# A change to a kernel

A Trainium2 kernel in raw Bass. Each change is traced through the code before it is run; then its result is given, and at the end why.

## The inputs

The reference program's inputs, by name, type and shape:

~~~text
x: float32 [2, 2048, 512]
ctx_1024: float32 [2, 154, 512]
itok_BxS2_4_31999: int32 [2, 154]
ctxb_2048x64: float32 [2, 154, 64]
mask_BxS2_ik0: int32 [2, 154]
L0_xattn_A: float32 [64, 64]
L0_xattn_Bmat: float32 [512, 64]
L0_xattn_Cmat: float32 [64, 512]
L0_xattn_W_in: float32 [512, 512]
L0_xattn_b_in: float32 [512]
L0_xattn_W_qkv: float32 [1536, 512]
L0_xattn_b_qkv: float32 [1536]
L0_xattn_W_o: float32 [512, 512]
L0_xattn_b_o: float32 [512]
L0_xattn_W_prog: float32 [512, 64]
L0_xattn_b_prog: float32 [512]
L0_xattn_g1: float32 [512]
L0_xattn_beta1: float32 [512]
L0_xattn_g2: float32 [512]
L0_xattn_beta2: float32 [512]
L1_xattn_Wq: float32 [512, 1024]
L1_xattn_bq: float32 [1024]
L1_xattn_Wk: float32 [512, 1024]
L1_xattn_bk: float32 [1024]
L1_xattn_Wv: float32 [512, 1024]
L1_xattn_bv: float32 [1024]
L1_xattn_Wo: float32 [1024, 512]
L1_xattn_bo: float32 [512]
L1_xattn_gamma: float32 [512]
L1_xattn_beta: float32 [512]
~~~

## The kernel

This version passes the check below. Parts that the changes do not touch are left out, as marked.

~~~python
from collections import Counter
from contextlib import ExitStack
import concourse.bass as bass
from concourse import mybir
F32 = mybir.dt.float32
F32R = mybir.dt.float32r
I32 = mybir.dt.int32
ALU = mybir.AluOpType
ACT = mybir.ActivationFunctionType
AX_X = mybir.AxisListType.X
P = 128
D = 512
KC = D // P
BATCH, SEQ = 2, 2048
TOKENS = BATCH * SEQ
BLOCK = 512
TILES = BLOCK // P
NBLK = TOKENS // BLOCK
BLK_PER_BATCH = SEQ // BLOCK
SLOTS = 2 * TILES
KEYS = 154
MAIN = P
REM = KEYS - MAIN
GAP = 32
CW = 2 * MAIN + 2 * GAP
HD = 64
PAIRW = 2 * KEYS
SECOND = MAIN + GAP
PW = SECOND + KEYS
STATE = 64
EPS = 1e-5
SCALE = 1.0 / 8.0
MASKED = 3.0e38
NO_KEY = 2.0e38
CHUNK = 16
CHUNKS = SEQ // CHUNK
ROUNDS = 2
SETTLED = 2.0 ** -18
def load_row(row):
    return row.rearrange("(a n) -> a n", a=1).broadcast_to([P, row.shape[0]])
PREV, CUR, NEXT = -1, 0, 1
def layer0_items(first=False, last=False):
    out = []
    a = lambda *x: out.append(x)
    steps = TILES * KC
    q_at = {8: 0, 10: 1, 12: 2, 14: 3}
    for g in range(steps):
        t, u = divmod(g, KC)
        tail = (CUR, t - 1) if t else (PREV, TILES - 1)
        has_tail = t > 0 or not first
        if g == 0 and not last:
            for j in range(TILES - 1):
                a("LD", NEXT, j)
        if g + 1 < steps:
            a("S", CUR, g + 1)
        elif not last:
            a("S", NEXT, 0)
        if not last:
            if g < TILES - 1:
                a("LN", NEXT, g)
            if g == 5:
                a("LN", NEXT, TILES - 1)
            if g == 2:
                a("XT", NEXT, 1)
            if g == 6:
                a("XT", NEXT, 3)
            if g in q_at:
                a("Q", NEXT, q_at[g])
        if has_tail and u == 1:
            a("WO", *tail)
        if has_tail and u == 3:
            a("YT", *tail)
        a("PT", CUR, g)
        if has_tail and u == 0:
            a("OT", *tail)
        if not last:
            if g == 1:
                a("XT", NEXT, 0)
            if g == 3:
                a("XT", NEXT, 2)
        a("PV", CUR, g)
        if u == 3:
            a("ON", CUR, t)
        if has_tail and u == 3:
            a("U", *tail)
            a("ST", *tail)
        if g == 3 and not last:
            a("LD", NEXT, TILES - 1)
    return out
def layer0_start():
    out = [("LD", NEXT, j) for j in range(TILES)]
    for j in range(TILES):
        out += [("LN", NEXT, j), ("XT", NEXT, j)]
    return out + [("Q", NEXT, c) for c in range(KC)] + [("S", NEXT, 0)]
def layer0_end():
    return [(k, CUR, TILES - 1) for k in ("OT", "WO", "YT", "U", "ST")]
def layer1_items(first=False, last=False):
    out = []
    a = lambda *x: out.append(x)
    pairs = 2 * KC
    steps = TILES * pairs
    ss_at, xt_at = {2: 0, 3: 1, 6: 2, 10: 3}, {4: 0, 7: 1, 8: 2, 11: 3}
    q_at = {g: c for c, g in enumerate((12, 14, 15, 18, 20, 22, 26, 28))}
    for g in range(steps):
        t, u = divmod(g, pairs)
        tail = (CUR, t - 1) if t else (PREV, TILES - 1)
        has_tail = t > 0 or not first
        if g == 0 and not last:
            for j in range(TILES - 1):
                a("LD", NEXT, j)
        if g + 1 < steps:
            a("S", CUR, g + 1)
        elif not last:
            a("S", NEXT, 0)
        if not last:
            if g in ss_at:
                a("SS", NEXT, ss_at[g])
            if g in xt_at:
                a("XT", NEXT, xt_at[g])
            if g in q_at:
                a("Q", NEXT, q_at[g])
        if u == 5:
            a("WO", CUR, 2 * t)
        if has_tail and u == 1:
            a("WO", tail[0], 2 * tail[1] + 1)
        a("PT", CUR, g)
        if u == 4:
            a("OT", CUR, 2 * t)
        if has_tail and u == 0:
            a("OT", tail[0], 2 * tail[1] + 1)
        a("PV", CUR, g)
        if u % KC == 3:
            a("ON", CUR, g // KC)
        if has_tail and u == 5:
            a("ST", *tail)
        if g == 5 and not last:
            a("LD", NEXT, TILES - 1)
    return out
def layer1_start():
    out = [("LD", NEXT, j) for j in range(TILES)]
    for j in range(TILES):
        out += [("SS", NEXT, j), ("XT", NEXT, j)]
    return out + [("Q", NEXT, c) for c in range(2 * KC)] + [("S", NEXT, 0)]
def layer1_end():
    return [("OT", CUR, 2 * TILES - 1), ("WO", CUR, 2 * TILES - 1), ("ST", CUR, TILES - 1)]
ALSO = {"SS": ("T",), "XT": ("T", "split"), "OT": ("T", "split"), "YT": ("T", "split"),
        "Q": ("G",), "U": ("G", "cat_read"), "WO": ("cat_read",)}
def counted(items, par):
    n = Counter()
    for kind, rel, idx in items:
        n[kind] += 1
        n.update(ALSO.get(kind, ()))
        if kind in ("LD", "ST"):
            n[kind, TILES * ((par + rel) % 2) + idx] += 1
    return n
class Item:
    def __init__(self, kind, blk, par, idx, seen, per=None, trip=0):
        self.kind, self.blk, self.par, self.idx = kind, blk, par, idx
        self.seen, self.per, self.trip = Counter(seen), per or {}, trip
    def done(self, x):
        return self.seen[x] + (self.per[x] * self.trip if self.per.get(x) else 0)
    def side(self, x):
        assert self.per.get(x, 0) % 2 == 0
        return self.seen[x] % 2
    @property
    def batch(self):
        return self.blk // BLK_PER_BATCH
    @property
    def tile(self):
        return self.blk * TILES + self.idx
    @property
    def slot(self):
        return TILES * self.par + self.idx
def walk(eng, start, items, end):
    base = Counter()
    def straight(some, n, par):
        for kind, rel, idx in some:
            yield Item(kind, n + rel, (par + rel) % 2, idx, base)
            base.update(counted([(kind, rel, idx)], par))
    yield from straight(start, -1, 1)
    yield from straight(items(first=True), 0, 0)
    body = items()
    trips = (NBLK - 2) // 2
    per = counted(body, 1) + counted(body, 0)
    with eng.Fori(0, trips, 1) as i:
        seen = Counter(base)
        for half in range(2):
            n, par = 2 * i + (1 + half), (1 + half) % 2
            for kind, rel, idx in body:
                yield Item(kind, n + rel, (par + rel) % 2, idx, seen, per, i)
                seen.update(counted([(kind, rel, idx)], par))
    for x in per:
        base[x] += per[x] * trips
    yield from straight(items(last=True), NBLK - 1, (NBLK - 1) % 2)
    yield from straight(end, NBLK - 1, (NBLK - 1) % 2)
def after(eng, sem, value):
    if isinstance(value, int) and value <= 0:
        return
    eng.wait_ge(sem, value)
class Chain:
    def __init__(self, eng, sem):
        self.eng, self.sem, self.n = eng, sem, 0
    def then(self, ins):
        self.n += 1
        ins.then_inc(self.sem, 1)
        self.eng.wait_ge(self.sem, self.n)
def product(nc, out, stationary, moving, start, stop):
    (sh, sl), (mh, ml) = stationary, moving
    nc.tensor.matmul(out, sh, mh, start=start, stop=False)
    nc.tensor.matmul(out, sh, ml, start=False, stop=False)
    return nc.tensor.matmul(out, sl, mh, start=False, stop=stop)
def build(nc, a, y_dram):
    scratch = nc.dram_tensor("x1_dram", (TOKENS, D), F32, kind="Internal").ap()
    with ExitStack() as ctx:
        sb, sem = makers(nc, ctx)
        keep = dict(
# ... lines 217 to 220 left out
            bank=[ctx.enter_context(nc.psum_tensor(f"bank{i}", [P, 512], F32)) for i in range(8)],
# ... lines 222 to 246 left out
def makers(nc, ctx):
    sb = lambda name, shape, dt: ctx.enter_context(nc.sbuf_tensor(name, shape, dt))
    sem = lambda name: ctx.enter_context(nc.semaphore(name))
    return sb, sem
def attention_tensors(sb, tag, pairs):
    width = pairs * P
    return dict(
        pairs=pairs,
# ... lines 255 to 262 left out
def evacuate_keys(nc, bank, l, u, bias):
    for e, (main, rem) in enumerate(((0, MAIN), (KEYS + REM, KEYS))):
        rows = slice(HD * e, HD * e + HD)
        nc.scalar.activation(l["kbd"][rows, :, u, main:main + MAIN],
                             bank[rows, 0:2 * MAIN].rearrange("p (b k) -> p b k", b=BATCH),
                             ACT.Identity, bias=bias[rows])
        last = nc.scalar.activation(l["kbd"][rows, :, u, rem:rem + REM],
                                    bank[rows, 2 * MAIN:CW].rearrange("p (b k) -> p b k", b=BATCH)[:, :, 0:REM],
                                    ACT.Identity, bias=bias[rows])
    return last
def evacuate_values(nc, bank, l, group, col):
    if group < BATCH:
        return nc.scalar.activation(l["vm"][:, group, col:col + D], bank[:], ACT.Copy)
    first = col // P
    for b in range(BATCH):
        for e in range(2):
            src = bank[GAP * b:GAP * b + REM, :].rearrange("p (u e d) -> p u e d", e=2, d=HD)[:, :, e, :]
            last = nc.scalar.activation(l["vr"][GAP * e:GAP * e + REM, b, first:first + D // P,
                                                HD * e:HD * e + HD], src, ACT.Copy)
    return last
def context_columns(group):
    return slice(group * MAIN, group * MAIN + (MAIN if group < BATCH else 2 * GAP))
def context_transposes(nc, bank, src, group, ident):
    w = MAIN if group < BATCH else 2 * GAP
    for k in range(KC):
        last = nc.tensor.transpose(bank[:, w * k:w * k + w], src[0:w, group, P * k:P * k + P], ident[0:w, 0:w])
    return last
def split_weight(nc, dve, l_pair, src, done):
    high, low = l_pair
    nc.vector.tensor_copy(high, src).then_inc(done[0], 1)
    done[1] += 1
    dve.wait_ge(done[0], done[1])
    nc.vector.tensor_tensor(low, src, high.bitcast(F32), ALU.subtract).then_inc(done[0], 1)
    done[1] += 1
def prepare_layer0(nc, ctx, sem, a, keep, l0):
    sb, _ = makers(nc, ctx)
    bank, ident = keep["bank"], keep["ident"]
    NQKV = 3 * KC
# ... lines 301 to 311 left out
    stats, mv = sb("ctx_stats", [P, 3, 6], F32), sb("ctx_mv", [P, 3, 2], F32)
    half, rstd = sb("ctx_minus_half", [P, 3], F32), sb("ctx_rstd", [P, 3], F32)
# ... lines 314 to 335 left out
    SMALL = 16 * 14
    block = ctx.enter_context(nc.Block())
    @block.sync
    def _(sp):
        sp.wait_ge(padded, 1)
        for b in range(BATCH):
            sp.dma_start(cx[:, b, :], a["ctx"][b, 0:MAIN, :]).then_inc(ctx_in, 16)
            sp.dma_start(cx[GAP * b:GAP * b + REM, 2, :], a["ctx"][b, MAIN:KEYS, :]).then_inc(ctx_in, 16)
        sp.dma_start(g1[:], load_row(a["g1"])).then_inc(row_in, 16)
        sp.dma_start(b1[:], load_row(a["beta1"])).then_inc(row_in, 16)
        wqkv = a["W_qkv"].rearrange("(m r p) n -> m p r n", p=P, r=KC)
        for m in (1, 2, 0):
            sp.dma_start(nat[:, KC * m:KC * m + KC, :], wqkv[m]).then_inc(w_in[m], 16)
        sp.dma_start(nat[:, NQKV:, :], a["W_o"].rearrange("(r p) n -> p r n", p=P)).then_inc(w_in[3], 16)
# ... lines 350 to 366 left out
        for n, (kind, i) in enumerate(jobs):
# ... lines 368 to 399 left out
    def _(pool):
        nc.gpsimd.memset(cx[0:2 * GAP, 2, :], 0.0).then_inc(padded, 1)
        nc.gpsimd.memset(bm[:], 0.0).then_inc(padded, 1)
        nc.gpsimd.memset(ppr[:], 0.0).then_inc(padded, 1)
        nc.gpsimd.memset(ident[:], 0.0).then_inc(pool_step, 1)
        nc.gpsimd.memset(half[:], -0.5).then_inc(pool_step, 1)
        pool.wait_ge(pool_step, 2)
        nc.gpsimd.affine_select(out=ident[:], in_=ident[:], compare_op=ALU.not_equal, fill=1.0, base=0,
                                pattern=[[-1, P]], channel_multiplier=1).then_inc(consts, 1)
        nc.gpsimd.memset(ones[:], 1.0).then_inc(consts, 1)
        nc.gpsimd.memset(l0["kbd"][:], 0.0).then_inc(zeroed, 1)
        nc.gpsimd.memset(l0["vr"][:], 0.0).then_inc(zeroed, 1)
        pool.wait_ge(ctx_stats, 1)
        nc.gpsimd.tensor_tensor(rstd[:], mv[:, :, 1], half[:], ALU.pow).then_inc(pool_step, 1)
        pool.wait_ge(pool_step, 3)
        for g in range(3):
            w = MAIN if g < BATCH else 2 * GAP
            nc.gpsimd.tensor_scalar(cxn[0:w, g, :], cx[0:w, g, :], mv[0:w, g, 0:1], rstd[0:w, g:g + 1],
                                    ALU.subtract, ALU.mult).then_inc(ctx_normed, 1)
        pool.wait_ge(ctx_normed, 3)
        nc.gpsimd.memset(keep["hu"][0:STATE, :, :], 0.0).then_inc(pool_step, 1)
        pool.wait_ge(pool_step, 4)
        nc.gpsimd.memset(keep["hu"][STATE:P, :, 0:1], 0.0)
    @block.vector
    def _(dve):
        step = Chain(dve, dve_step)
        step.then(nc.vector.memset(mv[:], 1.0))
        dve.wait_ge(ctx_in, 64)
        for g in range(3):
            w = MAIN if g < BATCH else 2 * GAP
            step.then(nc.vector.bn_stats(stats[0:w, g, :], cx[0:w, g, :]))
            step.then(nc.vector.bn_aggr(mv[0:w, g, :], stats[0:w, g, :]))
        nc.vector.tensor_scalar(mv[:, :, 1], mv[:, :, 1], EPS, None, ALU.add).then_inc(ctx_stats, 1)
        dve.wait_ge(row_in, 32)
        for r in rows_order:
            dve.wait_ge(w_in[r // KC], 16)
            step.then(nc.vector.tensor_tensor_reduce(out=product_out[:], in0=nat[:, r, :], in1=b1[:], scale=1.0,
                                                     scalar=0.0, op0=ALU.mult, op1=ALU.add,
                                                     accum_out=wb[:, r:r + 1]))
            nc.vector.tensor_tensor(nat[:, r, :], nat[:, r, :], g1[:], ALU.mult).then_inc(scaled, 1)
            if r == NQKV - 1:
                dve.wait_ge(small_in, SMALL)
                nc.vector.tensor_tensor(wbias[:, KC:], bqkv[:, KC:], wb[:, KC:], ALU.add).then_inc(biases, 1)
        step.then(nc.vector.tensor_tensor(wbias[:, 0:KC], bqkv[:, 0:KC], wb[:, 0:KC], ALU.add))
        nc.vector.tensor_scalar(l0["nbq"][:], wbias[:, 0:KC], -SCALE, None, ALU.mult)
        dve.wait_ge(consts, 2)
        dve.wait_ge(biases, 1)
        for k in range(KC):
            nc.vector.tensor_scalar(vb_wide[:, k, :], ones[:], wbias[:, 2 * KC + k:2 * KC + k + 1], None,
                                    ALU.mult).then_inc(vb_ready, 1)
        done = [split, 0]
        dve.wait_ge(drained, after_job["wT", KC - 1])
        split_weight(nc, dve, [w[:] for w in l0["wq"]], wt[:, 0], done)
        dve.wait_ge(drained, after_job["wT", NQKV + KC - 1])
        split_weight(nc, dve, [w[:] for w in l0["wo"]], wt[:, 3], done)
        dve.wait_ge(drained, after_job["mean", 0])
        for b in range(BATCH):
            nc.vector.tensor_scalar(mean_wide[:, b, :], ones[0:64, :], mean[:, b:b + 1], None,
                                    ALU.mult).then_inc(mean_ready, 1)
        dve.wait_ge(drained, after_job["wu", 0])
        for c in range(KC):
            ins = nc.vector.tensor_scalar(wug[:, c, :], wur[:, c, :], g2[:, c:c + 1], None, ALU.mult)
            step.then(ins)
        split_weight(nc, dve, [w[:] for w in l0["wu"]], wug[:], done)
        for b in range(BATCH):
            dve.wait_ge(drained, after_job["mod", b])
            nc.vector.tensor_tensor(l0["mod"][:, b, :], l0["mod"][:, b, :], bp[:], ALU.add)
        dve.wait_ge(drained, after_job["bo", 0])
        nc.vector.tensor_tensor(l0["bo"][:], l0["bo"][:], vbo[:], ALU.add)
# ... lines 469 to 471 left out
        for n, (kind, i) in enumerate(jobs):
# ... lines 473 to 526 left out
def scan_and_prepare_layer1(nc, ctx, sem, a, keep, l1):
    sb, _ = makers(nc, ctx)
    bank, ident, hu, aa = keep["bank"], keep["ident"], keep["hu"], keep["aa"]
    U = l1["pairs"]
    W = U * P
# ... lines 532 to 549 left out
    SMALL = 16 * (4 + 7)
    SCAN_STEPS = ROUNDS * CHUNK
    before = hu[:, :, 0:SEQ].rearrange("p b (c s) -> p b c s", s=CHUNK)
# ... lines 553 to 555 left out
    def _(sp):
        sp.dma_start(stq[:], a["Wq"].rearrange("(k p) n -> p k n", p=P)).then_inc(wq_in, 16)
        sp.dma_start(sto[:], a["Wo"].rearrange("(k p) n -> p k n", p=P)).then_inc(wo_in, 16)
        sp.wait_ge(padded, 1)
        for b in range(BATCH):
            sp.dma_start(cx[:, b, :], a["ctx"][b, 0:MAIN, :]).then_inc(small_in, 16)
            sp.dma_start(cx[GAP * b:GAP * b + REM, 2, :], a["ctx"][b, MAIN:KEYS, :]).then_inc(small_in, 16)
        sp.dma_start(stk[:], a["Wk"].rearrange("(k p) n -> p k n", p=P)).then_inc(wk_in, 16)
        for b in range(BATCH):
            sp.dma_start(mask_in[:, b, :], load_row(a["mask"][b])).then_inc(small_in, 16)
        sp.dma_start(bk[:], a["bk"].rearrange("(c p) -> p c", p=P), allow_slow_non_contiguous=True).then_inc(small_in, 16)
        sp.dma_start(bv[:], a["bv"].rearrange("(c p) -> p c", p=P), allow_slow_non_contiguous=True).then_inc(small_in, 16)
        sp.dma_start(l1["nbq"][:], a["bq"].rearrange("(c p) -> p c", p=P), allow_slow_non_contiguous=True).then_inc(small_in, 16)
        sp.dma_start(l1["bo"][:], load_row(a["bo"])).then_inc(small_in, 16)
        sp.dma_start(l1["gamma"][:], load_row(a["gamma"])).then_inc(small_in, 16)
        sp.wait_ge(split, 2)
        sp.dma_start(stq[:], a["Wv"].rearrange("(k p) n -> p k n", p=P)).then_inc(wv_in, 16)
        sp.dma_start(l1["beta"][:], load_row(a["beta"])).then_inc(wv_in, 16)
        sp.wait_ge(wv_in, 32)
    @block.gpsimd
    def _(pool):
        nc.gpsimd.memset(cx[0:2 * GAP, 2, :], 0.0).then_inc(padded, 1)
        nc.gpsimd.memset(ones[:], 1.0).then_inc(consts, 1)
        nc.gpsimd.memset(l1["kbd"][:], 0.0).then_inc(zeroed, 1)
        nc.gpsimd.memset(l1["vr"][:], 0.0).then_inc(zeroed, 1)
    @block.tensor
    def _(pe):
        def scan_step(t, s):
            for b in range(BATCH):
                pe.wait_ge(h_ready, BATCH * s + b + 1)
                nc.tensor.matmul(bank[b][0:STATE, 0:CHUNKS], aa[:], before[:, b, :, bass.ds(t, 1)],
                                 start=True, stop=True).then_inc(z_ready, 1)
# ... lines 588 to 591 left out
        pe.wait_ge(goods_ready, 1)
        nc.tensor.matmul(bank[2][0:1, 0:1], good[:], ones[0:STATE, 0:1], start=True, stop=True).then_inc(goods_summed, 1)
        pe.wait_ge(flag_ready, 1)
        unsettled = pe.value_load(flag[0:1, 0:1], min_val=0, max_val=1)
# ... lines 596 to 599 left out
        for n, (kind, i) in enumerate(jobs):
# ... lines 601 to 628 left out
    def _(act):
        def scan_step(t, s):
            for b in range(BATCH):
                act.wait_ge(z_ready, BATCH * s + b + 1)
                nc.scalar.activation(state[0:STATE, b, :, bass.ds(t, 1)], bank[b][0:STATE, 0:CHUNKS].unsqueeze(2),
                                     ACT.Silu).then_inc(h_ready, 1)
        act.sem_inc(h_ready, BATCH)
        for r in range(ROUNDS):
            with act.Fori(0, CHUNK - 1, 1) as t:
                scan_step(t, t + r * CHUNK)
            if r == ROUNDS - 1:
                act.wait_ge(ends_kept, 1)
            scan_step(CHUNK - 1, CHUNK - 1 + r * CHUNK)
        act.wait_ge(flag_ready, 1)
        unsettled = act.value_load(flag[0:1, 0:1], min_val=0, max_val=1)
        with act.If(unsettled > 0):
            with act.Fori(0, CHUNKS - ROUNDS, 1) as r:
                with act.Fori(0, CHUNK, 1) as t:
                    scan_step(t, r * CHUNK + t + SCAN_STEPS)
        for n, (kind, i) in enumerate(jobs):
            act.wait_ge(filled, n + 1)
            x = bank[n % 8]
            if kind == "ctxT":
                cols = context_columns(i)
                w = cols.stop - cols.start
                last = nc.scalar.activation(ct[:, :, cols], x[:, 0:KC * w].rearrange("p (k c) -> p k c", k=KC), ACT.Copy)
            elif kind == "keys":
                if i == 0:
                    act.wait_ge(small_in, SMALL)
                    act.wait_ge(zeroed, 2)
                last = evacuate_keys(nc, x, l1, i, bk[:, i:i + 1])
            elif kind == "values":
                last = evacuate_values(nc, x, l1, i[0], D * i[1])
            elif kind == "bo":
                last = nc.scalar.activation(vbo[:], x[:], ACT.Copy)
            last.then_inc(drained, 1)
    @block.vector
    def _(dve):
        step = Chain(dve, dve_step)
        done = [split, 0]
        dve.wait_ge(wq_in, 16)
        split_weight(nc, dve, [w[:] for w in l1["wq"]], stq[:], done)
        dve.wait_ge(h_ready, BATCH + BATCH * (ROUNDS - 1) * CHUNK)
        nc.vector.tensor_copy(ends[:], state[0:STATE, :, :, CHUNK - 1]).then_inc(ends_kept, 1)
        dve.wait_ge(wo_in, 16)
        split_weight(nc, dve, [w[:] for w in l1["wo"]], sto[:], done)
        dve.wait_ge(small_in, SMALL)
        step.then(nc.vector.tensor_scalar(l1["nbq"][:], l1["nbq"][:], -SCALE, None, ALU.mult))
        for h, (dst, src, n) in enumerate(((0, 0, KEYS), (REM, 0, MAIN), (0, MAIN, REM))):
            nc.vector.tensor_scalar(l1["mask"][:, :, min(h, 1), dst:dst + n], mask_in[:, :, src:src + n], 0, MASKED,
                                    ALU.is_equal, ALU.mult)
        dve.wait_ge(h_ready, BATCH + BATCH * SCAN_STEPS)
        dve.wait_ge(ends_kept, 1)
        now = state[0:STATE, :, :, CHUNK - 1]
        step.then(nc.vector.tensor_tensor(diff[:], now, ends[:], ALU.subtract))
        step.then(nc.vector.tensor_tensor(diff[:], diff[:], diff[:], ALU.mult))
        step.then(nc.vector.tensor_tensor(ends[:], now, now, ALU.mult))
        step.then(nc.vector.tensor_reduce(limit[:], ends[:].rearrange("p b c -> p (b c)"), AX_X, ALU.max))
        step.then(nc.vector.tensor_scalar(limit[:], limit[:], SETTLED * SETTLED, None, ALU.mult))
        step.then(nc.vector.tensor_scalar(diff[:], diff[:], limit[:], None, ALU.is_le))
        nc.vector.tensor_reduce(good[:], diff[:].rearrange("p b c -> p (b c)"), AX_X, ALU.add).then_inc(goods_ready, 1)
        dve.wait_ge(goods_summed, 1)
        nc.vector.tensor_scalar(flag[:], bank[2][0:1, 0:1], float(STATE * BATCH * CHUNKS) - 0.5, None,
                                ALU.is_lt).then_inc(flag_ready, 1)
        dve.wait_ge(consts, 1)
        for k in range(U):
            after(dve, wide_used, k - 3)
            nc.vector.tensor_scalar(bv_wide[:, k % 4, :], ones[:], bv[:, k:k + 1], None, ALU.mult).then_inc(wide_ready, 1)
        dve.wait_ge(drained, after_job["bo", 0])
        nc.vector.tensor_tensor(l1["bo"][:], l1["bo"][:], vbo[:], ALU.add)
def run_layer(nc, ctx, sem, layer, keep, l, src_dram, dst_dram):
    sb, _ = makers(nc, ctx)
    name = lambda x: f"{x}_l{layer}"
    U = l["pairs"]
    hu, cc, ident = keep["hu"], keep["cc"], keep["ident"]
    ring = sb(name("ring"), [P, SLOTS, D], F32)
# ... lines 705 to 711 left out
    sums = sb(name("sums"), [P, 2, 2 * KC], F32)
    inv = sb(name("inv"), [P, 2 * KC], F32)
    half = sb(name("minus_half"), [P, 1], F32)
    rstd = sb(name("rstd"), [P, 2], F32)
    stats, mv = sb(name("stats"), [P, 2, 6], F32), sb(name("mv"), [P, 2, 2], F32)
    if layer == 0:
        xn = sb(name("xn"), [P, 2, D], F32)
        yn = sb(name("yn"), [P, D], F32)
# ... lines 720 to 722 left out
    S, PT, O, T, G, W = keep["bank"][0:2], keep["bank"][2], keep["bank"][3], keep["bank"][4], keep["bank"][5:7], keep["bank"][7]
# ... lines 724 to 728 left out
        "probs_ready", "pt_filled", "pt_drained", "pv_done", "inverses", "heads_ready", "cat_used",
        "W_drained", "out_step", "out_stats", "out_rstd", "out_normed", "out_pool", "out_ready", "mask_ready",
        "passed_dve", "passed_pool")}
    plan = dict(
        start=layer0_start() if layer == 0 else layer1_start(),
        items=layer0_items if layer == 0 else layer1_items,
        end=layer0_end() if layer == 0 else layer1_end(),
    )
    rows = lambda it: bass.ds(it.tile * P, P)
    hu_flat = hu[:].rearrange("p b s -> p (b s)")
    hu_cols = lambda it: bass.ds(it.tile * P + it.batch + 1, P)
# ... lines 740 to 742 left out
    block = ctx.enter_context(nc.Block())
    @block.sync
    def _(sp):
        for it in walk(sp, **plan):
            if it.kind == "LD":
                stored = it.done(("ST", it.slot))
                if not isinstance(stored, int) or stored:
                    sp.wait_ge(slot_out[it.slot], 16 * stored)
                sp.dma_start(ring[:, it.slot, :], src_dram[rows(it), :]).then_inc(slot_in[it.slot], 16)
            elif it.kind == "ST":
                sp.wait_ge(s["out_ready"], it.done("ST") + 1)
                sp.dma_start(dst_dram[rows(it), :], ring[:, it.slot, :]).then_inc(slot_out[it.slot], 16)
        for i in range(SLOTS):
            sp.wait_ge(slot_out[i], 16 * (NBLK // 2))
    @block.tensor
    def _(pe):
        def transposes(it, chunk):
            after(pe, s["T_drained"], it.done("T"))
            for k in range(KC):
                last = nc.tensor.transpose(T[:, P * k:P * k + P], chunk(k), ident[:])
            last.then_inc(s["T_filled"], 1)
        for it in walk(pe, **plan):
            if it.kind == "SS":
                pe.wait_ge(s["hs_ready"], it.done("SS") + 1)
                after(pe, s["T_drained"], it.done("T"))
                nc.tensor.matmul(T[:], hs[:, it.side("SS"), :], cc[:], start=True, stop=True).then_inc(s["T_filled"], 1)
            elif it.kind == "XT":
                if layer == 0:
                    pe.wait_ge(s["tile_normed"], it.done("XT") + 1)
                    transposes(it, lambda k: xn[:, it.idx % 2, P * k:P * k + P])
                else:
# ... lines 774 to 780 left out
                last.then_inc(s["G_filled"], 1)
            elif it.kind == "S":
                t, u = divmod(it.idx, U)
                if it.idx == 0:
                    pe.wait_ge(s["G_drained"], it.done("G"))
                after(pe, s["probs_ready"], it.done("S") - 1)
                nc.tensor.matmul(S[it.idx % 2][:, 0:PAIRW], qt[it.par][:, u, P * t:P * t + P],
                                 kbd[:, bass.ds(it.batch * (U * PAIRW) + u * PAIRW, PAIRW)],
                                 start=True, stop=True).then_inc(s["scores_ready"], 1)
            elif it.kind == "PT":
                pe.wait_ge(s["probs_ready"], it.done("PT") + 1)
                after(pe, s["pt_drained"], it.done("PT"))
                side = it.idx % 2
# ... lines 794 to 796 left out
            elif it.kind == "PV":
                u, side = it.idx % U, it.idx % 2
                first, col = it.idx % KC == 0, P * (it.idx % KC)
                pe.wait_ge(s["pt_drained"], it.done("PT"))
                if first:
                    after(pe, s["heads_ready"], it.done("ON"))
                nc.tensor.matmul(O[:, col:col + P], pt[:, side, 2 * P:3 * P],
# ... lines 804 to 809 left out
            elif it.kind == "OT":
                pe.wait_ge(s["heads_ready"], it.done("ON"))
                transposes(it, lambda k: heads[:, P * k:P * k + P])
            elif it.kind == "WO":
# ... lines 814 to 816 left out
                    tile = it.done("WO") if layer == 0 else it.blk * TILES + it.idx // 2
                    after(pe, s["W_drained"], tile)
                for k in range(KC):
                    last = product(nc, W[:], [x[:, k, :] for x in cat], [w[:, KC * part + k, :] for w in l["wo"]],
                                   start=(k == 0 and part == 0), stop=(k == KC - 1 and (part == 1 or layer == 0)))
                last.then_inc(s["cat_used"], 1)
            elif it.kind == "YT":
                pe.wait_ge(s["out_normed"], it.done("YT") + 1)
                transposes(it, lambda k: yn[:, P * k:P * k + P])
            elif it.kind == "U":
                pe.wait_ge(s["T_drained"], it.done("T"))
                after(pe, s["G_drained"], it.done("G") - 1)
                for k in range(KC):
                    last = product(nc, G[it.side("G")][:, 0:P], [w[:, k, :] for w in l["wu"]],
                                   [x[:, k, :] for x in cat], start=(k == 0), stop=(k == KC - 1))
                last.then_inc(s["cat_used"], 1)
    @block.scalar
    def _(act):
        bank_T = T[:].rearrange("p (k c) -> p k c", k=KC)
        act.wait_ge(s["pads"], 1)
        for it in walk(act, **plan):
            if it.kind in ("XT", "OT", "YT"):
                act.wait_ge(s["T_filled"], it.done("T") + 1)
                if it.kind == "XT":
                    after(act, s["G_filled"], it.done("Q"))
                    dst = xt[0][:, :, P * it.idx:P * it.idx + P]
                else:
                    after(act, s["cat_used"], it.done("cat_read"))
                    dst = cat[0][:]
                nc.scalar.activation(dst, bank_T, ACT.Copy).then_inc(s["T_high"], 1)
            elif it.kind == "Q":
                act.wait_ge(s["G_filled"], it.done("Q") + 1)
                nc.scalar.activation(qt[it.par][:, it.idx, :], G[it.side("G")][:], ACT.Identity, scale=-SCALE,
                                     bias=l["nbq"][:, it.idx:it.idx + 1]).then_inc(s["G_drained"], 1)
            elif it.kind == "U":
                act.wait_ge(s["cat_used"], it.done("cat_read") + 1)
                nc.scalar.activation(hu_flat[STATE:P, hu_cols(it)], G[it.side("G")][STATE:P, 0:P], ACT.Identity,
                                     bias=l["ubias"][STATE:P]).then_inc(s["G_drained"], 1)
            elif it.kind == "S":
                side, o = it.idx % 2, it.idx // KC
                act.wait_ge(s["least_ready"], it.done("S") + 1)
                after(act, s["pt_filled"], it.done("S") - 1)
                for h in range(2):
                    col = 2 * (it.idx % KC) + h
                    last = nc.scalar.activation(probs[:, side, SECOND * h:SECOND * h + KEYS], S[side][:, KEYS * h:KEYS * h + KEYS],
                                                ACT.Exp, scale=-1.0, bias=least[:, it.idx % 4, h:h + 1],
                                                accum_out=sums[:, o % 2, col:col + 1])
                last.then_inc(s["probs_ready"], 1)
    @block.vector
    def _(dve):
        bank_T = T[:].rearrange("p (k c) -> p k c", k=KC)
        def statistics(which, x, step, count, ready):
            nc.vector.bn_stats(stats[:, which, :], x).then_inc(step, 1)
            dve.wait_ge(step, 2 * count + 1)
            dve.sem_inc(s["passed_dve"], 1)
            nc.vector.bn_aggr(mv[:, which, :], stats[:, which, :]).then_inc(step, 1)
            dve.wait_ge(step, 2 * count + 2)
            nc.vector.tensor_scalar(mv[:, which, 1:2], mv[:, which, 1:2], EPS, None, ALU.add).then_inc(ready, 1)
        for it in walk(dve, **plan):
            if it.kind == "LN":
                dve.wait_ge(slot_in[it.slot], 16 * it.done(("LD", it.slot)))
                after(dve, s["tile_normed"], it.done("LN"))
                statistics(0, ring[:, it.slot, :], s["tile_step"], it.done("LN"), s["tile_stats"])
            elif it.kind == "SS":
                dve.wait_ge(slot_in[it.slot], 16 * it.done(("LD", it.slot)))
                dve.wait_ge(s["T_filled"], it.done("T") + 1)
                nc.vector.tensor_tensor(ring[:, it.slot, :], T[:], ring[:, it.slot, :], ALU.add).then_inc(s["T_drained"], 1)
            elif it.kind in ("XT", "OT", "YT"):
                dve.wait_ge(s["T_high"], it.done("split") + 1)
                high, low = ([x[:, :, P * it.idx:P * it.idx + P] for x in xt] if it.kind == "XT" else [x[:] for x in cat])
                nc.vector.tensor_tensor(low, bank_T, high.bitcast(F32), ALU.subtract).then_inc(s["T_drained"], 1)
            elif it.kind == "S":
                if layer == 1 and it.idx == 0:
                    after(dve, s["least_ready"], it.done("S"))
                    nc.vector.tensor_copy(mask[:].rearrange("p h k -> p (h k)"), l["mask"][:].rearrange("p b h k -> p (b h k)")[
                        :, bass.ds(it.batch * PAIRW, PAIRW)]).then_inc(s["mask_ready"], 1)
                    dve.wait_ge(s["mask_ready"], it.blk + 1)
                dve.wait_ge(s["scores_ready"], it.done("S") + 1)
                after(dve, s["probs_ready"], it.done("S") - 3)
# ... lines 896 to 906 left out
            elif it.kind == "PT":
                dve.wait_ge(s["pt_filled"], it.done("PT") + 1)
                after(dve, s["pv_done"], it.done("PT") - 1)
                nc.vector.tensor_copy(pt[:, it.idx % 2, :], PT[:, 0:3 * P]).then_inc(s["pt_drained"], 1)
            elif it.kind == "ON":
                dve.wait_ge(s["pv_done"], KC * (it.done("ON") + 1))
                nc.vector.reciprocal(inv[:], sums[:, it.idx % 2, :]).then_inc(s["inverses"], 1)
                dve.wait_ge(s["inverses"], it.done("ON") + 1)
                nc.vector.tensor_tensor(heads[:].rearrange("p (h d) -> p h d", d=HD), O[:].rearrange("p (h d) -> p h d", d=HD),
                                        inv[:].unsqueeze(2).to_broadcast([P, 2 * KC, HD]), ALU.mult).then_inc(s["heads_ready"], 1)
            elif it.kind == "WO" and (layer == 0 or it.idx % 2 == 1):
                tile = it.blk * TILES + (it.idx if layer == 0 else it.idx // 2)
                slot = TILES * it.par + (it.idx if layer == 0 else it.idx // 2)
                x = ring[:, slot, :]
                dve.wait_ge(s["cat_used"], it.done("cat_read") + 1)
                dve.wait_ge(s["bias_added"], tile + 1)
                nc.vector.tensor_tensor(x, W[:], x, ALU.add).then_inc(s["W_drained"], 1)
                dve.wait_ge(s["W_drained"], tile + 1)
                after(dve, s["out_normed"], tile)
                statistics(1, x, s["out_step"], tile, s["out_stats"])
    @block.gpsimd
    def _(pool):
        nc.gpsimd.memset(probs[:], 0.0)
        nc.gpsimd.memset(half[:], -0.5).then_inc(s["pads"], 1)
        pool.wait_ge(s["pads"], 1)
        for it in walk(pool, **plan):
            if it.kind == "LN":
                x = ring[:, it.slot, :]
                pool.wait_ge(s["tile_stats"], it.done("LN") + 1)
                nc.gpsimd.tensor_tensor(rstd[:, 0:1], mv[:, 0, 1:2], half[:], ALU.pow).then_inc(s["tile_rstd"], 1)
                pool.wait_ge(s["tile_rstd"], it.done("LN") + 1)
                after(pool, s["T_filled"], it.done("T"))
                pool.sem_inc(s["passed_pool"], 1)
                nc.gpsimd.tensor_scalar(xn[:, it.idx % 2, :], x, mv[:, 0, 0:1], rstd[:, 0:1], ALU.subtract,
                                        ALU.mult).then_inc(s["tile_normed"], 1)
                pool.wait_ge(s["tile_normed"], it.done("LN") + 1)
                nc.gpsimd.tensor_tensor(x, x, l["bo"][:], ALU.add).then_inc(s["bias_added"], 1)
            elif it.kind == "SS":
                after(pool, s["T_filled"], it.done("T"))
                nc.gpsimd.tensor_copy(hs[:, it.side("SS"), :], hu_flat[:, hu_cols(it)]).then_inc(s["hs_ready"], 1)
            elif it.kind == "XT" and layer == 1:
                x = ring[:, it.slot, :]
                pool.wait_ge(s["T_filled"], it.done("T") + 1)
                nc.gpsimd.tensor_tensor(x, x, l["bo"][:], ALU.add).then_inc(s["bias_added"], 1)
            elif it.kind == "WO" and (layer == 0 or it.idx % 2 == 1):
                tile = it.blk * TILES + (it.idx if layer == 0 else it.idx // 2)
                x = ring[:, TILES * it.par + (it.idx if layer == 0 else it.idx // 2), :]
                pool.wait_ge(s["out_stats"], tile + 1)
                nc.gpsimd.tensor_tensor(rstd[:, 1:2], mv[:, 1, 1:2], half[:], ALU.pow).then_inc(s["out_rstd"], 1)
                pool.wait_ge(s["out_rstd"], tile + 1)
                if layer == 0:
                    after(pool, s["T_filled"], it.done("T"))
                pool.sem_inc(s["passed_pool"], 1)
                nc.gpsimd.tensor_scalar(yn[:] if layer == 0 else x, x, mv[:, 1, 0:1], rstd[:, 1:2], ALU.subtract,
                                        ALU.mult).then_inc(s["out_normed"], 1)
                pool.wait_ge(s["out_normed"], tile + 1)
                if layer == 0:
                    pool.sem_inc(s["passed_pool"], 1)
                    nc.gpsimd.tensor_tensor(x, x, l["mod"][:].rearrange("p b n -> p (b n)")[:, bass.ds(it.batch * D, D)],
                                            ALU.add).then_inc(s["out_ready"], 1)
                else:
                    nc.gpsimd.tensor_tensor(x, x, l["gamma"][:], ALU.mult).then_inc(s["out_pool"], 1)
                    pool.wait_ge(s["out_pool"], tile + 1)
                    nc.gpsimd.tensor_tensor(x, x, l["beta"][:], ALU.add).then_inc(s["out_ready"], 1)
_INS = {
    "x": "x", "ctx": "ctx_1024", "pp": "ctxb_2048x64", "mask": "mask_BxS2_ik0",
# ... lines 973 to 979 left out
def kernel(**inputs):
# ... lines 981 to 986 left out
    for short, name in _INS.items():
# ... lines 988 to 991 left out
        args[short] = nc.dram_tensor(f"in_{short}_dram", x.shape, _mybir.dt.from_np(x.dtype), kind="ExternalInput").ap()
    y = nc.dram_tensor("y_dram", (TOKENS, D), _mybir.dt.float32, kind="ExternalOutput").ap()
# ... lines 994 to 997 left out
~~~

## The check

Each version is built for the chip and then run in the instruction-level simulator with its race detector on. The run must end, and the outputs must be finite and agree with the reference within bounds. A version can fail by a data race, a semaphore race, a deadlock, NaN or inf, wrong values, a read of memory that it has not written, or a refusal by the build. The simulator fills memory that was never written with NaN and refuses most reads of bytes that still belong to an earlier tile.

## Change 1, to the kernel above

~~~diff
--- before.py
+++ after.py
@@ -39,110 +39,50 @@
 def load_row(row):
     return row.rearrange("(a n) -> a n", a=1).broadcast_to([P, row.shape[0]])
 PREV, CUR, NEXT = -1, 0, 1
-def layer0_items(first=False, last=False):
-    out = []
-    a = lambda *x: out.append(x)
+AHEAD, FILL, TURN, VALUES, DRAIN, REFILL, STORE = range(7)
+def layer0_places():
     steps = TILES * KC
-    q_at = {8: 0, 10: 1, 12: 2, 14: 3}
-    for g in range(steps):
-        t, u = divmod(g, KC)
-        tail = (CUR, t - 1) if t else (PREV, TILES - 1)
-        has_tail = t > 0 or not first
-        if g == 0 and not last:
-            for j in range(TILES - 1):
-                a("LD", NEXT, j)
-        if g + 1 < steps:
-            a("S", CUR, g + 1)
-        elif not last:
-            a("S", NEXT, 0)
-        if not last:
-            if g < TILES - 1:
-                a("LN", NEXT, g)
-            if g == 5:
-                a("LN", NEXT, TILES - 1)
-            if g == 2:
-                a("XT", NEXT, 1)
-            if g == 6:
-                a("XT", NEXT, 3)
-            if g in q_at:
-                a("Q", NEXT, q_at[g])
-        if has_tail and u == 1:
-            a("WO", *tail)
-        if has_tail and u == 3:
-            a("YT", *tail)
-        a("PT", CUR, g)
-        if has_tail and u == 0:
-            a("OT", *tail)
-        if not last:
-            if g == 1:
-                a("XT", NEXT, 0)
-            if g == 3:
-                a("XT", NEXT, 2)
-        a("PV", CUR, g)
-        if u == 3:
-            a("ON", CUR, t)
-        if has_tail and u == 3:
-            a("U", *tail)
-            a("ST", *tail)
-        if g == 3 and not last:
-            a("LD", NEXT, TILES - 1)
-    return out
-def layer0_start():
-    out = [("LD", NEXT, j) for j in range(TILES)]
-    for j in range(TILES):
-        out += [("LN", NEXT, j), ("XT", NEXT, j)]
-    return out + [("Q", NEXT, c) for c in range(KC)] + [("S", NEXT, 0)]
-def layer0_end():
-    return [(k, CUR, TILES - 1) for k in ("OT", "WO", "YT", "U", "ST")]
-def layer1_items(first=False, last=False):
-    out = []
-    a = lambda *x: out.append(x)
+    put = [(g - 1, AHEAD, "S", g) for g in range(steps)] + [(g, TURN, "PT", g) for g in range(steps)]
+    put += [(g + 1, VALUES, "PV", g) for g in range(steps)]
+    for t in range(TILES):
+        end = KC * (t + 1)
+        put += [(end, DRAIN, "ON", t), (end + 1, REFILL, "OT", t), (end + 2, REFILL, "WO", t), (end + 3, DRAIN, "RD", t),
+                (end + 4, REFILL, "YT", t), (end + 5, DRAIN, "U", t), (end + 4, STORE, "ST", t)]
+    for j, (load, norm, turn) in enumerate(((0, 0, 1), (0, 1, 3), (0, 3, 5), (4, 6, 8))):
+        put += [(load - steps, STORE, "LD", j), (norm - steps, STORE, "LN", j), (turn - steps, FILL, "XT", j)]
+    put += [(g, FILL, "Q", c) for c, g in enumerate((9 - steps, 12 - steps, 15 - steps, 0))]
+    return steps, put
+def layer1_places():
     pairs = 2 * KC
     steps = TILES * pairs
-    ss_at, xt_at = {2: 0, 3: 1, 6: 2, 10: 3}, {4: 0, 7: 1, 8: 2, 11: 3}
-    q_at = {g: c for c, g in enumerate((12, 14, 15, 18, 20, 22, 26, 28))}
-    for g in range(steps):
-        t, u = divmod(g, pairs)
-        tail = (CUR, t - 1) if t else (PREV, TILES - 1)
-        has_tail = t > 0 or not first
-        if g == 0 and not last:
-            for j in range(TILES - 1):
-                a("LD", NEXT, j)
-        if g + 1 < steps:
-            a("S", CUR, g + 1)
-        elif not last:
-            a("S", NEXT, 0)
-        if not last:
-            if g in ss_at:
-                a("SS", NEXT, ss_at[g])
-            if g in xt_at:
-                a("XT", NEXT, xt_at[g])
-            if g in q_at:
-                a("Q", NEXT, q_at[g])
-        if u == 5:
-            a("WO", CUR, 2 * t)
-        if has_tail and u == 1:
-            a("WO", tail[0], 2 * tail[1] + 1)
-        a("PT", CUR, g)
-        if u == 4:
-            a("OT", CUR, 2 * t)
-        if has_tail and u == 0:
-            a("OT", tail[0], 2 * tail[1] + 1)
-        a("PV", CUR, g)
-        if u % KC == 3:
-            a("ON", CUR, g // KC)
-        if has_tail and u == 5:
-            a("ST", *tail)
-        if g == 5 and not last:
-            a("LD", NEXT, TILES - 1)
-    return out
-def layer1_start():
-    out = [("LD", NEXT, j) for j in range(TILES)]
-    for j in range(TILES):
-        out += [("SS", NEXT, j), ("XT", NEXT, j)]
-    return out + [("Q", NEXT, c) for c in range(2 * KC)] + [("S", NEXT, 0)]
-def layer1_end():
-    return [("OT", CUR, 2 * TILES - 1), ("WO", CUR, 2 * TILES - 1), ("ST", CUR, TILES - 1)]
+    put = [(g - 1, AHEAD, "S", g) for g in range(steps)] + [(g, TURN, "PT", g) for g in range(steps)]
+    put += [(g + 1, VALUES, "PV", g) for g in range(steps)]
+    for o in range(2 * TILES):
+        end = KC * (o + 1)
+        put += [(end, DRAIN, "ON", o), (end + 1, REFILL, "OT", o), (end + 2, REFILL, "WO", o)]
+        if o % 2:
+            put += [(end + 3, DRAIN, "RD", o // 2), (end + 6, STORE, "ST", o // 2)]
+    for j, (load, add, turn) in enumerate(((0, 5, 6), (0, 6, 7), (0, 7, 8), (6, 9, 10))):
+        put += [(load - steps, STORE, "LD", j), (add - steps, FILL, "SS", j), (turn - steps, FILL, "XT", j)]
+    put += [(g, FILL, "Q", c) for c, g in enumerate((12 - steps, 16 - steps, 20 - steps, 24 - steps, 28 - steps, 0, 2, 4))]
+    return steps, put
+class Plan:
+    def __init__(self, steps, put):
+        self.steps, self.put = steps, sorted(put, key=lambda x: (x[0], x[1]))
+    def start(self):
+        return [(kind, NEXT, idx) for step, _, kind, idx in self.put if step < 0]
+    def items(self, first=False, last=False):
+        at = []
+        for rel in (PREV, CUR, NEXT):
+            if (rel == PREV and first) or (rel == NEXT and last):
+                continue
+            for step, phase, kind, idx in self.put:
+                here = step + rel * -self.steps
+                if 0 <= here < self.steps:
+                    at.append((here, phase, kind, rel, idx))
+        return [(kind, rel, idx) for _, _, kind, rel, idx in sorted(at, key=lambda x: (x[0], x[1]))]
+    def end(self):
+        return [(kind, CUR, idx) for step, _, kind, idx in self.put if step >= self.steps]
 ALSO = {"SS": ("T",), "XT": ("T", "split"), "OT": ("T", "split"), "YT": ("T", "split"),
         "Q": ("G",), "U": ("G", "cat_read"), "WO": ("cat_read",)}
 def counted(items, par):
@@ -171,15 +111,15 @@
     @property
     def slot(self):
         return TILES * self.par + self.idx
-def walk(eng, start, items, end):
+def walk(eng, plan):
     base = Counter()
     def straight(some, n, par):
         for kind, rel, idx in some:
             yield Item(kind, n + rel, (par + rel) % 2, idx, base)
             base.update(counted([(kind, rel, idx)], par))
-    yield from straight(start, -1, 1)
-    yield from straight(items(first=True), 0, 0)
-    body = items()
+    yield from straight(plan.start(), -1, 1)
+    yield from straight(plan.items(first=True), 0, 0)
+    body = plan.items()
     trips = (NBLK - 2) // 2
     per = counted(body, 1) + counted(body, 0)
     with eng.Fori(0, trips, 1) as i:
@@ -191,8 +131,8 @@
                 seen.update(counted([(kind, rel, idx)], par))
     for x in per:
         base[x] += per[x] * trips
-    yield from straight(items(last=True), NBLK - 1, (NBLK - 1) % 2)
-    yield from straight(end, NBLK - 1, (NBLK - 1) % 2)
+    yield from straight(plan.items(last=True), NBLK - 1, (NBLK - 1) % 2)
+    yield from straight(plan.end(), NBLK - 1, (NBLK - 1) % 2)
 def after(eng, sem, value):
     if isinstance(value, int) and value <= 0:
         return
@@ -712,7 +652,7 @@
     sums = sb(name("sums"), [P, 2, 2 * KC], F32)
     inv = sb(name("inv"), [P, 2 * KC], F32)
     half = sb(name("minus_half"), [P, 1], F32)
-    rstd = sb(name("rstd"), [P, 2], F32)
+    rstd = sb(name("rstd"), [P, 2, 2], F32)
     stats, mv = sb(name("stats"), [P, 2, 6], F32), sb(name("mv"), [P, 2, 2], F32)
     if layer == 0:
         xn = sb(name("xn"), [P, 2, D], F32)
@@ -729,11 +669,7 @@
         "probs_ready", "pt_filled", "pt_drained", "pv_done", "inverses", "heads_ready", "cat_used",
         "W_drained", "out_step", "out_stats", "out_rstd", "out_normed", "out_pool", "out_ready", "mask_ready",
         "passed_dve", "passed_pool")}
-    plan = dict(
-        start=layer0_start() if layer == 0 else layer1_start(),
-        items=layer0_items if layer == 0 else layer1_items,
-        end=layer0_end() if layer == 0 else layer1_end(),
-    )
+    plan = Plan(*(layer0_places() if layer == 0 else layer1_places()))
     rows = lambda it: bass.ds(it.tile * P, P)
     hu_flat = hu[:].rearrange("p b s -> p (b s)")
     hu_cols = lambda it: bass.ds(it.tile * P + it.batch + 1, P)
@@ -743,7 +679,7 @@
     block = ctx.enter_context(nc.Block())
     @block.sync
     def _(sp):
-        for it in walk(sp, **plan):
+        for it in walk(sp, plan):
             if it.kind == "LD":
                 stored = it.done(("ST", it.slot))
                 if not isinstance(stored, int) or stored:
@@ -761,7 +697,7 @@
             for k in range(KC):
                 last = nc.tensor.transpose(T[:, P * k:P * k + P], chunk(k), ident[:])
             last.then_inc(s["T_filled"], 1)
-        for it in walk(pe, **plan):
+        for it in walk(pe, plan):
             if it.kind == "SS":
                 pe.wait_ge(s["hs_ready"], it.done("SS") + 1)
                 after(pe, s["T_drained"], it.done("T"))
@@ -781,7 +717,7 @@
                 last.then_inc(s["G_filled"], 1)
             elif it.kind == "S":
                 t, u = divmod(it.idx, U)
-                if it.idx == 0:
+                if it.idx < U:
                     pe.wait_ge(s["G_drained"], it.done("G"))
                 after(pe, s["probs_ready"], it.done("S") - 1)
                 nc.tensor.matmul(S[it.idx % 2][:, 0:PAIRW], qt[it.par][:, u, P * t:P * t + P],
@@ -797,7 +733,7 @@
             elif it.kind == "PV":
                 u, side = it.idx % U, it.idx % 2
                 first, col = it.idx % KC == 0, P * (it.idx % KC)
-                pe.wait_ge(s["pt_drained"], it.done("PT"))
+                pe.wait_ge(s["pt_drained"], it.done("PV") + 1)
                 if first:
                     after(pe, s["heads_ready"], it.done("ON"))
                 nc.tensor.matmul(O[:, col:col + P], pt[:, side, 2 * P:3 * P],
@@ -834,7 +770,7 @@
     def _(act):
         bank_T = T[:].rearrange("p (k c) -> p k c", k=KC)
         act.wait_ge(s["pads"], 1)
-        for it in walk(act, **plan):
+        for it in walk(act, plan):
             if it.kind in ("XT", "OT", "YT"):
                 act.wait_ge(s["T_filled"], it.done("T") + 1)
                 if it.kind == "XT":
@@ -871,8 +807,9 @@
             dve.sem_inc(s["passed_dve"], 1)
             nc.vector.bn_aggr(mv[:, which, :], stats[:, which, :]).then_inc(step, 1)
             dve.wait_ge(step, 2 * count + 2)
+            nc.vector.tensor_scalar(mv[:, which, 0:1], mv[:, which, 0:1], -1.0, None, ALU.mult)
             nc.vector.tensor_scalar(mv[:, which, 1:2], mv[:, which, 1:2], EPS, None, ALU.add).then_inc(ready, 1)
-        for it in walk(dve, **plan):
+        for it in walk(dve, plan):
             if it.kind == "LN":
                 dve.wait_ge(slot_in[it.slot], 16 * it.done(("LD", it.slot)))
                 after(dve, s["tile_normed"], it.done("LN"))
@@ -914,11 +851,9 @@
                 dve.wait_ge(s["inverses"], it.done("ON") + 1)
                 nc.vector.tensor_tensor(heads[:].rearrange("p (h d) -> p h d", d=HD), O[:].rearrange("p (h d) -> p h d", d=HD),
                                         inv[:].unsqueeze(2).to_broadcast([P, 2 * KC, HD]), ALU.mult).then_inc(s["heads_ready"], 1)
-            elif it.kind == "WO" and (layer == 0 or it.idx % 2 == 1):
-                tile = it.blk * TILES + (it.idx if layer == 0 else it.idx // 2)
-                slot = TILES * it.par + (it.idx if layer == 0 else it.idx // 2)
-                x = ring[:, slot, :]
-                dve.wait_ge(s["cat_used"], it.done("cat_read") + 1)
+            elif it.kind == "RD":
+                tile, x = it.done("RD"), ring[:, it.slot, :]
+                dve.wait_ge(s["cat_used"], it.done("cat_read"))
                 dve.wait_ge(s["bias_added"], tile + 1)
                 nc.vector.tensor_tensor(x, W[:], x, ALU.add).then_inc(s["W_drained"], 1)
                 dve.wait_ge(s["W_drained"], tile + 1)
@@ -929,16 +864,20 @@
         nc.gpsimd.memset(probs[:], 0.0)
         nc.gpsimd.memset(half[:], -0.5).then_inc(s["pads"], 1)
         pool.wait_ge(s["pads"], 1)
-        for it in walk(pool, **plan):
+        def normalised(which, out, x, step, count, done):
+            nc.gpsimd.tensor_tensor(rstd[:, which, 0:1], mv[:, which, 1:2], half[:], ALU.pow).then_inc(step, 1)
+            pool.wait_ge(step, 2 * count + 1)
+            nc.gpsimd.tensor_tensor(rstd[:, which, 1:2], mv[:, which, 0:1], rstd[:, which, 0:1], ALU.mult).then_inc(step, 1)
+            pool.wait_ge(step, 2 * count + 2)
+            if layer == 0:
+                after(pool, s["T_filled"], it.done("T"))
+            pool.sem_inc(s["passed_pool"], 1)
+            nc.gpsimd.tensor_scalar(out, x, rstd[:, which, 0:1], rstd[:, which, 1:2], ALU.mult, ALU.add).then_inc(done, 1)
+        for it in walk(pool, plan):
             if it.kind == "LN":
                 x = ring[:, it.slot, :]
                 pool.wait_ge(s["tile_stats"], it.done("LN") + 1)
-                nc.gpsimd.tensor_tensor(rstd[:, 0:1], mv[:, 0, 1:2], half[:], ALU.pow).then_inc(s["tile_rstd"], 1)
-                pool.wait_ge(s["tile_rstd"], it.done("LN") + 1)
-                after(pool, s["T_filled"], it.done("T"))
-                pool.sem_inc(s["passed_pool"], 1)
-                nc.gpsimd.tensor_scalar(xn[:, it.idx % 2, :], x, mv[:, 0, 0:1], rstd[:, 0:1], ALU.subtract,
-                                        ALU.mult).then_inc(s["tile_normed"], 1)
+                normalised(0, xn[:, it.idx % 2, :], x, s["tile_rstd"], it.done("LN"), s["tile_normed"])
                 pool.wait_ge(s["tile_normed"], it.done("LN") + 1)
                 nc.gpsimd.tensor_tensor(x, x, l["bo"][:], ALU.add).then_inc(s["bias_added"], 1)
             elif it.kind == "SS":
@@ -948,17 +887,10 @@
                 x = ring[:, it.slot, :]
                 pool.wait_ge(s["T_filled"], it.done("T") + 1)
                 nc.gpsimd.tensor_tensor(x, x, l["bo"][:], ALU.add).then_inc(s["bias_added"], 1)
-            elif it.kind == "WO" and (layer == 0 or it.idx % 2 == 1):
-                tile = it.blk * TILES + (it.idx if layer == 0 else it.idx // 2)
-                x = ring[:, TILES * it.par + (it.idx if layer == 0 else it.idx // 2), :]
+            elif it.kind == "RD":
+                tile, x = it.done("RD"), ring[:, it.slot, :]
                 pool.wait_ge(s["out_stats"], tile + 1)
-                nc.gpsimd.tensor_tensor(rstd[:, 1:2], mv[:, 1, 1:2], half[:], ALU.pow).then_inc(s["out_rstd"], 1)
-                pool.wait_ge(s["out_rstd"], tile + 1)
-                if layer == 0:
-                    after(pool, s["T_filled"], it.done("T"))
-                pool.sem_inc(s["passed_pool"], 1)
-                nc.gpsimd.tensor_scalar(yn[:] if layer == 0 else x, x, mv[:, 1, 0:1], rstd[:, 1:2], ALU.subtract,
-                                        ALU.mult).then_inc(s["out_normed"], 1)
+                normalised(1, yn[:] if layer == 0 else x, x, s["out_rstd"], tile, s["out_normed"])
                 pool.wait_ge(s["out_normed"], tile + 1)
                 if layer == 0:
                     pool.sem_inc(s["passed_pool"], 1)
~~~

### Trace

1. Hunks in order.
 - The item lists become `layer0_places`/`layer1_places` plus class `Plan`. Each item gets a step relative to its own block and a phase. A new kind "RD" takes over the W-bank drain. PV moves one step later, and some Q items move into their own block.
 - `walk` takes the plan object.
 - `rstd` grows from [P,2] to [P,2,2].
 - PE: the S wait on `G_drained` covers `it.idx < U`. PV waits `pt_drained >= done("PV") + 1`.
 - DVE: `statistics` negates the mean in `mv`. The WO branch becomes RD and waits `cat_used >= done("cat_read")`.
 - Pool: `normalised` computes x*rstd + (-mean*rstd), with two increments on the step semaphore. Its WO branch becomes RD.

2. New names and operands. `normalised` closes over `it`, which the Pool function's `for` assigns before each call. `rstd[:, which, 0:1]` is written by the pow and awaited at `2 * count + 1`. Slot 1 is awaited at `2 * count + 2`, before `tensor_scalar` reads both. All of these are SBUF operands on GpSimd, as its lack of PSUM access requires. The rstd growth is 8 bytes per partition.

3. Negated mean: does Pool read it too early? The multiply on `mv[:, which, 0:1]` has no increment of its own, but the next DVE instruction carries `.then_inc(ready, 1)`. The DVE queue is strict FIFO, and the Trainium skill's VectorE page (DVE Perf Modes) says the next op does not start until the pipe empties. The two instructions touch different columns, and `bn_aggr` is awaited before both. The algebra matches (x - mean)*rstd. Closed.

4. Layer 0 places, for tile t with end = 4(t+1): ON is at end, OT at end+1, WO at end+2, RD at end+3, YT and ST at end+4, U at end+5. PV g is at g+1. For tile 3 that gives PV 15 and ON at 16, OT 17, WO 18, RD 19, YT and ST 20, U 21. For tile 2 it gives YT and ST at 16 and U at 17. Items for the coming block have negative steps: LD at -16 and -12, LN at -16, -15, -13, -10, XT at -15, -13, -11, -8, Q at -7, -4, -1, and S 0 at -1. Q 3 is at 0.

5. Pipeline distances as intended by these places. `pt` has two sides: DVE at PT g waits `pv_done >= g - 1`, so PV g-2 (step g-1) has finished reading. Cat goes OT, WO, YT, then U in DRAIN at end+5, before the next tile's OT in REFILL of that same step. S 3 is at step 2, after Q 3 at step 0, and the widened `G_drained` wait covers it. The intended order is coherent.

6. Does `Plan.items` produce that order? `start()` emits `step < 0` with NEXT and n = -1, which is block 0. A negative step therefore means "during the block before", so in `items` a NEXT entry should land at step + steps. The line is `here = step + rel * -self.steps`.
 - rel = NEXT = 1: here = step - 16, so steps 16 to 21 are selected. PV 15, ON 3, OT 3 and the rest are labelled as the next block's.
 - rel = PREV = -1: here = step + 16, so steps -16 to -1 are selected. LD, LN, XT, Q and S 0 are labelled as the previous block's.
 - rel = CUR = 0: unaffected.
 The two labels are swapped relative to `start()` and `end()`.

7. First straight block, layer 0, `items(first=True)`: PREV is skipped, leaving CUR and NEXT. Step 0 sorted by phase: S 1 CUR (AHEAD), Q 3 CUR (FILL), PT 0 CUR (TURN), PV 15 NEXT (VALUES), ON 3 NEXT (DRAIN), YT 2 NEXT (REFILL), ST 2 NEXT (STORE). Step 1 has S 2, PT 1, PV 0, U 2 NEXT and OT 3 NEXT. Step 2 has WO 3 NEXT. Step 3 has RD 3 NEXT, the first RD of the walk.

8. PE through step 0:
 - PV 15 has `done("PV")` = 0, so it waits `pt_drained >= 1`, which PT 0 supplies. `side = it.idx % 2` is 1, while PT 0 wrote `pt[:, 0, :]`, so PV 15 reads `pt` side 1 before any PT item wrote it. No printed line initialises it. The remaining PV lines and the allocation of `pt` are left out, so whether those bytes hold NaN or an earlier phase's data is not settled.
 - `pv_done` then reaches 1, going by the count that ON relies on.
 - YT 2 executes `pe.wait_ge(s["out_normed"], it.done("YT") + 1)`, that is >= 1.

9. Who increments `out_normed`? Only Pool, in `normalised(1, ...)` under RD, after `pool.wait_ge(s["out_stats"], tile + 1)` with tile 0. `out_stats` comes from DVE's `statistics(1, ...)`, also under RD. The first RD is at step 3, and on DVE it first waits `cat_used >= done("cat_read")`. The items before it include U 2 and WO 3, so the value is 2. Those `cat_used` increments belong to PE items at steps 1 and 2, behind the YT wait. PE waits for Pool, Pool for DVE, and DVE for PE.

10. A second closure of the same cycle. DVE at ON 3 (step 0) executes `dve.wait_ge(s["pv_done"], KC * (it.done("ON") + 1))`, which is >= 4. Only PV 15 precedes it, and PV 0 sits at step 1 behind PE's YT. DVE therefore stops before RD at value 1. SP at ST 2 waits `out_ready >= 1`, also made under RD. No other queue can raise any of these values.

11. Could an unordered access be met earlier? DVE PT 1, the next writer of `pt` side 1, stands behind ON's wait for `pv_done >= 4`, so it cannot overlap PV 15's read. The start list is correctly labelled: `LD`, `LN`, `XT`, Q 0 to 2 and S 0 go to block 0. Pool's LN 2 waits `T_filled >= done("T")`, which covers XT 0 before `xn[:, 0, :]` is rewritten. No race is found in this prefix.

12. Would the later blocks matter? In the loop body LD would be labelled PREV and would reload the wrong block, but execution does not get there. Layer 1 has the same swap through the same `Plan`.

13. Weighing. The swapped sign is certain on every schedule and stops layer 0 in step 0 of its first block: PE at YT on `out_normed`, DVE at ON on `pv_done`. The read of `pt` side 1 comes slightly sooner but rests on hidden lines and on what those bytes hold, so NaN or an unwritten read is the secondary possibility. The forecast is a deadlock.

Verdict before the run: it deadlocks (chance of passing: 2 in 100).

### Result

The version read memory that it had not written, or went out of bounds.

~~~text
RuntimeError: Attempt to read data for sbuf tensor probsT_l0 (id: 62) accessed memory that's potentially conflicting with
  - wt (line 188, 
~~~

## Trying a fix

Step 6 found the swapped labels; step 8 found the symptom. `probsT_l0` is likely `pt`: `PV` 15 read its unwritten side 1, over bytes of the earlier `wt`. The message is cut after "line 188". In `Plan.items`, `rel` must multiply plus `self.steps`.

~~~diff
--- before.py
+++ after.py
@@ -78,5 +78,5 @@
                 continue
             for step, phase, kind, idx in self.put:
-                here = step + rel * -self.steps
+                here = step + rel * self.steps
                 if 0 <= here < self.steps:
                     at.append((here, phase, kind, rel, idx))
~~~

Negative steps now belong to NEXT and steps past the end to PREV, so the first block starts without `PV` 15. Recounted orders keep `PV` after its `PT`, `RD` between `WO` and `YT`, and each `LD` after its slot's `ST`; no wait points forward. The loop and layer 1 run this plan for the first time, and the left-out `Q`, `XT` and `WO` waits are the remaining risk. Chance of passing: 85 in 100.

The patched version passed the check.

The run confirms the swapped sign as the fault of `Plan.items`; the patched version was not run on a chip. The patch cures the order itself, adds no wait and gives up no part of the change. That `probsT_l0` is `pt` stays a guess at a left-out line, as the try's "likely" says. The forecast's "`RD` between `WO` and `YT`" fits layer 0 alone, since layer 1 has no `YT`.

## Why change 1 failed

The deciding rule is the check's: it refuses most reads of bytes that still belong to an earlier tile, and this matmul's read is one of them. Before the change, `PV` followed `PT` of the same index within one step, and its wait for `done("PT")` counted that copy.

On a chip (not run) the matmul would use stale bytes, and by the code's waits PE, DVE and Pool would then stall.

The trace in hindsight. Step 13 went wrong: the read "rests on hidden lines and on what those bytes hold". The check fails a read of unwritten memory by a matmul like this one whatever the bytes hold, and it also refuses most reads of bytes that still belong to an earlier tile, this one among them. Steps 8 and 11 had already shown that the copy into side 1 cannot come first. On PE, `PV` 15 comes before `YT` 2, the wait at which PE would stall, so the read is both certain and earlier.

The deadlock of steps 9 and 10 holds by the printed waits (not run), but execution never reached it. The patched version does not have it.

Step 3 rests on an incomplete citation. The Trainium skill's VectorE page (DVE Perf Modes) calls the DRAIN "not a data-visibility fence" and says that an op that is not held starts earlier, so that sentence does not prove that the increment on the second `tensor_scalar` covers the first one's write. The patched version keeps those lines.

To carry over. When a schedule is generated from step offsets, work out the first block's list and, for each item that reads a double-buffered side, check that a write of that same side comes before it; a count wait that a write of the other side meets does not prove that this side was written. A certain unwritten read ahead of a stalled wait on the same queue is met first.
